# Two-layer transformer kernel: packed inputs, per-group weight loads, start-up order and where the attention scale is applied

A Trainium2 kernel in Tile, reviewed for correctness before it was run.

## The reference

~~~python
import numpy as np
import jax
import jax.numpy as jnp
def _softmax(x, axis=-1):
    return jax.nn.softmax(x, axis=axis)
def _gelu(x):
    return jax.nn.gelu(x, approximate=True)
def _silu(x):
    return jax.nn.silu(x)
def _sigmoid(x):
    return jax.nn.sigmoid(x)
def _layernorm(x, axis=-1, eps=1e-05):
    m = jnp.mean(x, axis=axis, keepdims=True)
    v = jnp.var(x, axis=axis, keepdims=True)
    return (x - m) / jnp.sqrt(v + eps)
def _scatter_add(tgt, idx, src, axis=0):
    return tgt.at[idx].add(src)
def _segment_sum(src, seg, n):
    return jax.ops.segment_sum(src, seg, n)
kernel_name = 'mk_prb_d2_jaxref_r4_e6f30c'
def setup_inputs(seed: int=0):
    np.random.seed(seed)
    _w = jnp.asarray
    def _L0_attn_setup():
        import jax, jax.numpy as jnp
        import numpy as np
        B, S, D = (2, 512, 256)
        H, L = (16, 64)
        ROPE_BASE = 10000.0
        def _rope_tables(seq_len, dim):
            inv_freq = 1.0 / ROPE_BASE ** (2.0 * jnp.arange(0, dim // 2, dtype=jnp.float32) / dim)
            pos = jnp.arange(seq_len, dtype=jnp.float32)
            ang = pos[:, None] * inv_freq[None, :]
            cos = jnp.cos(ang).reshape(1, seq_len, 1, dim // 2)
            sin = jnp.sin(ang).reshape(1, seq_len, 1, dim // 2)
            return (cos, sin)
        def _apply_rope(t, cos, sin):
            tr = t.reshape(*t.shape[:-1], -1, 2)
            x0, x1 = (tr[..., 0], tr[..., 1])
            out = jnp.concatenate([x0 * cos - x1 * sin, x0 * sin + x1 * cos], axis=-1)
            return out.reshape(t.shape)
        key = jax.random.key(seed)
        ks = jax.random.split(key, 5)
        scale = 0.03
        return {'x': jax.random.normal(ks[0], (B, S, D), dtype=jnp.float32), 'Wq': jax.random.normal(ks[1], (D, H * L), dtype=jnp.float32) * scale, 'bq': jnp.zeros((H * L,), dtype=jnp.float32), 'Wk': jax.random.normal(ks[2], (D, H * L), dtype=jnp.float32) * scale, 'bk': jnp.zeros((H * L,), dtype=jnp.float32), 'Wv': jax.random.normal(ks[3], (D, H * L), dtype=jnp.float32) * scale, 'bv': jnp.zeros((H * L,), dtype=jnp.float32), 'Wo': jax.random.normal(ks[4], (H * L, D), dtype=jnp.float32) * scale, 'bo': jnp.zeros((D,), dtype=jnp.float32)}
    _L0_attn_in = _L0_attn_setup()
    def _L0_ffn_setup():
        import jax, jax.numpy as jnp
        import numpy as np
        EPS = 1e-05
        key = jax.random.key(seed)
        kx, kw, kb = jax.random.split(key, 3)
        B, S, K, N = (8, 2048, 256, 256)
        x = jax.random.normal(kx, (B, S, K), dtype=jnp.float32)
        W = jax.random.normal(kw, (N, K), dtype=jnp.float32) * 0.02
        weight_scale = jnp.maximum(jnp.max(jnp.abs(W), axis=1, keepdims=True) / 127.0, EPS)
        weight_int8 = jnp.clip(jnp.round(W / weight_scale), -128, 127).astype(jnp.int8)
        bias = jax.random.normal(kb, (N,), dtype=jnp.float32) * 0.01
        return {'x': x, 'weight_int8': weight_int8, 'weight_scale': weight_scale, 'bias': bias}
    _L0_ffn_in = _L0_ffn_setup()
    def _L1_attn_setup():
        import jax, jax.numpy as jnp
        import numpy as np
        B, N, D, K = (2, 1024, 256, 64)
        key = jax.random.key(seed)
        k1, k2, k3 = jax.random.split(key, 3)
        return {'x': jax.random.normal(k1, (B, N, D), dtype=jnp.float32), 'compare_left': jax.random.normal(k2, (D, K), dtype=jnp.float32) * 0.05, 'compare_right': jax.random.normal(k3, (D, K), dtype=jnp.float32) * 0.05, 'threshold': jnp.zeros((1,), dtype=jnp.float32), 'gate_bias': jnp.zeros((1,), dtype=jnp.float32)}
    _L1_attn_in = _L1_attn_setup()
    def _L1_ffn_setup():
        import jax, jax.numpy as jnp
        import numpy as np
        DIM = 256
        def _reference_tuple_inner(x, W_r, W_k, W_v, mu_r, mu_k):
            B, T, C = x.shape
            x_prev = jnp.concatenate([jnp.zeros((B, 1, C), x.dtype), x[:, :-1, :]], axis=1)
            xr = mu_r * x + (1.0 - mu_r) * x_prev
            xk = mu_k * x + (1.0 - mu_k) * x_prev
            r = jax.nn.sigmoid(jnp.einsum('btc,dc->btd', xr, W_r))
            k = jnp.einsum('btc,dc->btd', xk, W_k)
            k_act = jnp.square(jax.nn.relu(k))
            out = r * jnp.einsum('btc,dc->btd', k_act, W_v)
            new_state = x[:, -1, :]
            return (out, new_state)
        key = jax.random.key(seed)
        ks = jax.random.split(key, 6)
        B, T, C = (8, 512, DIM)
        x = jax.random.normal(ks[0], (B, T, C), dtype=jnp.float32)
        s = 1.0 / np.sqrt(C)
        W_r = jax.random.uniform(ks[1], (C, C), jnp.float32, -s, s)
        W_k = jax.random.uniform(ks[2], (C, C), jnp.float32, -s, s)
        W_v = jax.random.uniform(ks[3], (C, C), jnp.float32, -s, s)
        mu_r = jax.random.uniform(ks[4], (C,), jnp.float32)
        mu_k = jax.random.uniform(ks[5], (C,), jnp.float32)
        return {'x': x, 'W_r': W_r, 'W_k': W_k, 'W_v': W_v, 'mu_r': mu_r, 'mu_k': mu_k}
    _L1_ffn_in = _L1_ffn_setup()
    _d = {'L0_attn_x': _L0_attn_in['x'], 'L0_attn_Wq': _L0_attn_in['Wq'], 'L0_attn_bq': _L0_attn_in['bq'], 'L0_attn_Wk': _L0_attn_in['Wk'], 'L0_attn_bk': _L0_attn_in['bk'], 'L0_attn_Wv': _L0_attn_in['Wv'], 'L0_attn_bv': _L0_attn_in['bv'], 'L0_attn_Wo': _L0_attn_in['Wo'], 'L0_attn_bo': _L0_attn_in['bo'], 'L0_ffn_weight_int8': _L0_ffn_in['weight_int8'], 'L0_ffn_weight_scale': _L0_ffn_in['weight_scale'], 'L0_ffn_bias': _L0_ffn_in['bias'], 'L1_attn_compare_left': _L1_attn_in['compare_left'], 'L1_attn_compare_right': _L1_attn_in['compare_right'], 'L1_attn_threshold': _L1_attn_in['threshold'], 'L1_attn_gate_bias': _L1_attn_in['gate_bias'], 'L1_ffn_W_r': _L1_ffn_in['W_r'], 'L1_ffn_W_k': _L1_ffn_in['W_k'], 'L1_ffn_W_v': _L1_ffn_in['W_v'], 'L1_ffn_mu_r': _L1_ffn_in['mu_r'], 'L1_ffn_mu_k': _L1_ffn_in['mu_k']}
    _x0 = _d['L0_attn_x']
    _d['L0_attn_x'] = jax.random.normal(jax.random.fold_in(jax.random.key(seed), 1), (8, 512, 256), dtype=_x0.dtype)
    del _x0
    return _d
def reference(L0_attn_x, L0_attn_Wq, L0_attn_bq, L0_attn_Wk, L0_attn_bk, L0_attn_Wv, L0_attn_bv, L0_attn_Wo, L0_attn_bo, L0_ffn_weight_int8, L0_ffn_weight_scale, L0_ffn_bias, L1_attn_compare_left, L1_attn_compare_right, L1_attn_threshold, L1_attn_gate_bias, L1_ffn_W_r, L1_ffn_W_k, L1_ffn_W_v, L1_ffn_mu_r, L1_ffn_mu_k):
    def _L0_attn_ref(x, Wq, bq, Wk, bk, Wv, bv, Wo, bo):
        import jax, jax.numpy as jnp
        import numpy as np
        B, S, D = (2, 512, 256)
        H, L = (16, 64)
        ROPE_BASE = 10000.0
        def _rope_tables(seq_len, dim):
            inv_freq = 1.0 / ROPE_BASE ** (2.0 * jnp.arange(0, dim // 2, dtype=jnp.float32) / dim)
            pos = jnp.arange(seq_len, dtype=jnp.float32)
            ang = pos[:, None] * inv_freq[None, :]
            cos = jnp.cos(ang).reshape(1, seq_len, 1, dim // 2)
            sin = jnp.sin(ang).reshape(1, seq_len, 1, dim // 2)
            return (cos, sin)
        def _apply_rope(t, cos, sin):
            tr = t.reshape(*t.shape[:-1], -1, 2)
            x0, x1 = (tr[..., 0], tr[..., 1])
            out = jnp.concatenate([x0 * cos - x1 * sin, x0 * sin + x1 * cos], axis=-1)
            return out.reshape(t.shape)
        b, s, _ = x.shape
        q = (x @ Wq + bq).reshape(b, s, H, L)
        k = (x @ Wk + bk).reshape(b, s, H, L)
        v = (x @ Wv + bv).reshape(b, s, H, L)
        cos, sin = _rope_tables(s, L)
        q = _apply_rope(q, cos, sin)
        k = _apply_rope(k, cos, sin)
        q = jnp.transpose(q, (0, 2, 1, 3))
        k = jnp.transpose(k, (0, 2, 1, 3))
        v = jnp.transpose(v, (0, 2, 1, 3))
        scores = jnp.einsum('bnqd,bnkd->bnqk', q, k) / jnp.sqrt(jnp.float32(L))
        causal = jnp.arange(s)[None, :] <= jnp.arange(s)[:, None]
        scores = jnp.where(causal, scores, -1000000000.0)
        attn = jax.nn.softmax(scores, axis=-1)
        attended = jnp.einsum('bnqk,bnkd->bnqd', attn, v)
        attended = jnp.transpose(attended, (0, 2, 1, 3)).reshape(b, s, H * L)
        return attended @ Wo + bo
    def _L0_ffn_ref(x, weight_int8, weight_scale, bias):
        import jax, jax.numpy as jnp
        import numpy as np
        EPS = 1e-05
        B, S, K = x.shape
        x2 = x.reshape(-1, K)
        x_scale = jnp.maximum(jnp.abs(x2).max() / 127.0, EPS)
        x_int8 = jnp.clip(jnp.round(x2 / x_scale), -128, 127).astype(jnp.int8)
        acc_i32 = jax.lax.dot_general(x_int8, weight_int8.T, dimension_numbers=(((1,), (0,)), ((), ())), preferred_element_type=jnp.int32)
        out = acc_i32.astype(jnp.float32) * x_scale * weight_scale.T
        out = out + bias
        return out.reshape(B, S, -1)
    def _L1_attn_ref(x, compare_left, compare_right, threshold, gate_bias):
        import jax, jax.numpy as jnp
        import numpy as np
        B, N, D, K = (2, 1024, 256, 64)
        dim = x.shape[-1]
        left = x @ compare_left
        right = x @ compare_right
        comparison = jnp.einsum('bik,bjk->bij', left, right) / jnp.sqrt(jnp.float32(dim))
        mask = (comparison > threshold).astype(x.dtype)
        gated = jax.nn.softmax(comparison + gate_bias, axis=-1)
        return mask * gated @ x
    def _L1_ffn_ref(x, W_r, W_k, W_v, mu_r, mu_k):
        import jax, jax.numpy as jnp
        import numpy as np
        DIM = 256
        def _reference_tuple_inner(x, W_r, W_k, W_v, mu_r, mu_k):
            B, T, C = x.shape
            x_prev = jnp.concatenate([jnp.zeros((B, 1, C), x.dtype), x[:, :-1, :]], axis=1)
            xr = mu_r * x + (1.0 - mu_r) * x_prev
            xk = mu_k * x + (1.0 - mu_k) * x_prev
            r = jax.nn.sigmoid(jnp.einsum('btc,dc->btd', xr, W_r))
            k = jnp.einsum('btc,dc->btd', xk, W_k)
            k_act = jnp.square(jax.nn.relu(k))
            out = r * jnp.einsum('btc,dc->btd', k_act, W_v)
            new_state = x[:, -1, :]
            return (out, new_state)
        return _reference_tuple_inner(x, W_r, W_k, W_v, mu_r, mu_k)[0]
    x = L0_attn_x
    xn = _layernorm(x, axis=-1)
    x = x + _L0_attn_ref(xn, L0_attn_Wq, L0_attn_bq, L0_attn_Wk, L0_attn_bk, L0_attn_Wv, L0_attn_bv, L0_attn_Wo, L0_attn_bo) + _L0_ffn_ref(xn, L0_ffn_weight_int8, L0_ffn_weight_scale, L0_ffn_bias)
    xn = _layernorm(x, axis=-1)
    x = x + _L1_attn_ref(xn, L1_attn_compare_left, L1_attn_compare_right, L1_attn_threshold, L1_attn_gate_bias) + _L1_ffn_ref(xn, L1_ffn_W_r, L1_ffn_W_k, L1_ffn_W_v, L1_ffn_mu_r, L1_ffn_mu_k)
    return x
_drawn_inputs = setup_inputs
def setup_inputs(seed=0):
    import zlib
    import numpy as np
    out = dict(_drawn_inputs(seed))
    spreads = {'L0_attn_bq': (0.0, 0.8),
     'L0_attn_bk': (0.0, 0.8),
     'L0_attn_bv': (0.0, 0.1),
     'L0_attn_bo': (0.0, 0.1)}
    factors = {'L0_attn_Wq': 5.069,
     'L0_attn_Wk': 4.985,
     'L0_ffn_bias': 3.717,
     'L1_ffn_W_r': 3.359,
     'L1_ffn_mu_r': 6.863}
    for name, (base, spread) in spreads.items():
        noise = np.random.default_rng([zlib.crc32(name.encode()), seed]).standard_normal(out[name].shape)
        drawn = base * np.exp(spread * noise) if base else spread * noise
        out[name] = jnp.asarray(drawn.astype(out[name].dtype))
    for name, factor in factors.items():
        out[name] = (out[name] * factor).astype(out[name].dtype)
    return out
~~~

## The kernel before

This version passed the check below.

~~~python
from contextlib import ExitStack
import concourse.bass as bass
import concourse.tile as tile
from concourse import bass_isa, mybir
from concourse.masks import make_causal_mask, make_identity
from concourse._compat import with_exitstack
F32 = mybir.dt.float32
BF16 = mybir.dt.bfloat16
I8 = mybir.dt.int8
AF = mybir.ActivationFunctionType
ALU = mybir.AluOpType
AX = mybir.AxisListType
PSUM = bass.MemoryType.PSUM
P = 128
B, S, D = 8, 512, 256
H, L = 16, 64
NT = S // P
NK = D // P
NG = H // 4
NP = H // 2
KC = 64
LN_EPS = 1e-5
Q_EPS = 1e-5
MASKED = 1e9
BIG = 3.0e38
Q_AT = (0, P, 3 * P, 6 * P)
K_AT = (0, 4 * P, 8 * P, 7 * P)
PACKED = 10 * P
ROUND = 12582912.0
@with_exitstack
def two_layers(
    ctx: ExitStack, tc, x, Wq, bq, Wk, bk, Wv, bv, Wo, bo, w8, wscale, fbias,
    cl, cr, thr, gbias, Wr, Wkk, Wvv, mu_r, mu_k, cos, sin, out,
):
    nc = tc.nc
    const = ctx.enter_context(tc.tile_pool(name="const", bufs=1))
    big = ctx.enter_context(tc.tile_pool(name="big", bufs=B + 1))
    small = ctx.enter_context(tc.tile_pool(name="small", bufs=8))
    xpool = ctx.enter_context(tc.tile_pool(name="xpool", bufs=2))
    ps = ctx.enter_context(tc.tile_pool(name="ps", bufs=8, space=PSUM))
    def bank(name):
        return ps.tile([P, S], F32, tag="b", name=name)
    def load_x(b):
        t = xpool.tile([P, NT, D], F32, tag="x", name=f"x_{b}")
        nc.sync.dma_start(t, x[b].rearrange("(t p) c -> p t c", p=P))
        return t
    x_first = load_x(0)
    ident = const.tile([P, P], F32, name="ident")
    make_identity(nc, ident)
    cmask = const.tile([P, S], F32, name="cmask")
    nc.gpsimd.memset(cmask[:, : S - P], 0.0)
    make_causal_mask(nc, cmask[:, S - P :], mask_val=MASKED)
    mhalf = const.tile([P, NT], F32, name="mhalf")
    nc.gpsimd.memset(mhalf, -0.5)
    crl = const.tile([P, NK, 2 * KC], F32, name="crl")
    w2 = const.tile([P, 3, NK, D], F32, name="w2")
    mus = const.tile([P, 2, NK], F32, name="mus")
    nmus = const.tile([P, 2, NK], F32, name="nmus")
    tg = const.tile([P, 2], F32, name="tg")
    def load_second():
        nc.scalar.dma_start(crl[:, :, :KC], cl.rearrange("(k p) n -> p k n", p=P))
        nc.scalar.dma_start(crl[:, :, KC:], cr.rearrange("(k p) n -> p k n", p=P))
        nc.vector.tensor_scalar(crl[:, :, :KC], crl[:, :, :KC], 1.0 / D**0.5, None, ALU.mult)
        for j, w in enumerate((Wr, Wkk, Wvv)):
            nc.scalar.dma_start(w2[:, j], w.rearrange("(k p) n -> p k n", p=P))
        nc.scalar.dma_start(mus[:, 0, :], mu_r)
        nc.scalar.dma_start(mus[:, 1, :], mu_k)
        nc.scalar.dma_start(tg[:, 0:1], thr.to_broadcast([P, 1]))
        nc.scalar.dma_start(tg[:, 1:2], gbias.to_broadcast([P, 1]))
        nc.vector.tensor_scalar(nmus, mus, -1.0, 1.0, ALU.mult, ALU.add)
    def normalise(src, dst, name):
        st = small.tile([P, NT, 6], F32, tag="st", name=f"st_{name}", bufs=2)
        mv = small.tile([P, NT, 2], F32, tag="mv", name=f"mv_{name}", bufs=2)
        for t in range(NT):
            nc.vector.bn_stats(st[:, t, :], src[:, t, :])
        for t in range(NT):
            nc.vector.bn_aggr(mv[:, t, :], st[:, t, :])
        ve = small.tile([P, NT], F32, tag="ve", name=f"ve_{name}", bufs=2)
        nc.vector.tensor_scalar(ve, mv[:, :, 1], LN_EPS, None, ALU.add)
        rstd = small.tile([P, NT], F32, tag="rstd", name=f"rstd_{name}", bufs=2)
        nc.gpsimd.tensor_tensor(rstd, ve, mhalf, ALU.pow)
        for t in range(NT):
            nc.vector.tensor_scalar(
                dst[:, t, :], src[:, t, :], mv[:, t, 0:1], rstd[:, t : t + 1],
                ALU.subtract, ALU.mult,
            )
    x1s = {}
    with ExitStack() as c0:
        def pool(name, bufs, **kw):
            return c0.enter_context(tc.tile_pool(name=name, bufs=bufs, **kw))
        wp = pool("w0", 1)
        work = pool("work", 2)
        qk = pool("qk", 4)
        prob = pool("prob", 2)
        attp = pool("att", NP + 3)
        wqkv = [wp.tile([P, NK, H * L], F32, name=f"w{n}") for n in "qkv"]
        bqk = wp.tile([P, 2, 2 * NG], F32, name="bqk")
        cs = wp.tile([P, 2, S], F32, name="cs")
        bvt = wp.tile([P, NP], F32, name="bvt")
        wo = wp.tile([P, NP, D], F32, name="wo")
        w8i = wp.tile([P, NK, D // 4], mybir.dt.int32, name="w8i")
        w8b = wp.tile([P, NK, D], BF16, name="w8b")
        wsc = wp.tile([P, 2, D], F32, name="wsc")
        bob = wp.tile([P, 2, D], F32, name="bob")
        nc.scalar.dma_start(bqk[:, 0, :], bq)
        nc.scalar.dma_start(bqk[:, 1, :], bk)
        for t, w in zip(wqkv, (Wq, Wk, Wv)):
            nc.scalar.dma_start(t, w.rearrange("(k p) n -> p k n", p=P))
        nc.scalar.dma_start(cs[:, 0, :], cos)
        nc.scalar.dma_start(cs[:, 1, :], sin)
        nc.scalar.dma_start(bvt, bv)
        qscale = -1.0 / L**0.5
        nc.vector.tensor_scalar(wqkv[0], wqkv[0], qscale, None, ALU.mult)
        nc.vector.tensor_scalar(bqk[:, 0, :], bqk[:, 0, :], qscale, None, ALU.mult)
        def load_rest():
            nc.scalar.dma_start(wo, Wo.rearrange("(c p) n -> p c n", p=P))
            nc.scalar.dma_start(w8i, w8.rearrange("(k p) n -> p k n", p=P))
            nc.vector.tensor_copy(w8b, w8i.bitcast(I8))
            for j in range(2):
                nc.scalar.dma_start(wsc[:, j, :], wscale.to_broadcast([P, D]))
            fb = work.tile([P, D], F32, tag="fb", name="fb", bufs=1)
            nc.scalar.dma_start(fb, fbias.to_broadcast([P, D]))
            nc.scalar.dma_start(bob[:, 0, :], bo.to_broadcast([P, D]))
            nc.gpsimd.tensor_tensor(bob[:, 0, :], bob[:, 0, :], fb, ALU.add)
            nc.gpsimd.tensor_copy(bob[:, 1, :], bob[:, 0, :])
        xnT = {}
        amax = wp.tile([P, B], F32, name="amax")
        def prepare(b):
            xt = x_first if b == 0 else load_x(b)
            xn = work.tile([P, NT, D], F32, tag="xn", name=f"xn_{b}", bufs=1)
            normalise(xt, xn, f"a{b}")
            nc.vector.tensor_reduce(
                amax[:, b : b + 1], xn, AX.XY, ALU.max, apply_absolute_value=True
            )
            xnT[b] = big.tile([P, NK, S], F32, tag="big", name=f"xnT_{b}")
            for k in range(NK):
                pb = bank(f"pxt_{b}_{k}")
                for t in range(NT):
                    nc.tensor.transpose(
                        pb[:, bass.ts(t, P)], xn[:, t, bass.ts(k, P)], ident
                    )
                nc.scalar.copy(xnT[b][:, k, :], pb)
        xs = wp.tile([P, 2], F32, name="xs")
        def scale_of_x():
            m = small.tile([P, 1], F32, tag="m", name="m", bufs=1)
            nc.vector.tensor_reduce(m, amax, AX.X, ALU.max)
            g = small.tile([P, 1], F32, tag="g", name="g", bufs=1)
            nc.gpsimd.partition_all_reduce(g, m, P, bass_isa.ReduceOp.max)
            nc.vector.tensor_scalar(xs[:, 0:1], g, 1.0 / 127.0, Q_EPS, ALU.mult, ALU.max)
            nc.vector.reciprocal(xs[:, 1:2], xs[:, 0:1])
        xqs = {}
        def quantise(b):
            r = work.tile([P, NK, S], F32, tag="r", name=f"r_{b}", bufs=1)
            nc.vector.tensor_scalar(r, xnT[b], xs[:, 1:2], ROUND, ALU.mult, ALU.add)
            xq = work.tile([P, NK, S], BF16, tag="xq", name=f"xq_{b}", bufs=1)
            nc.vector.tensor_scalar(xq, r, -ROUND, -128.0, ALU.add, ALU.max)
            nc.vector.tensor_scalar(xq, xq, 127.0, None, ALU.min)
            xqs[b] = xq
            x1s[b] = big.tile([P, NT, D], F32, tag="big", name=f"x1_{b}")
            xqs[b, "x"] = load_x(b)
        atts = {}
        def finish(b, half):
            xq, xt = xqs[b], xqs[b, "x"]
            acc = bank(f"acc_{b}_{half}").rearrange("p (j n) -> p j n", j=2)
            for j in range(2):
                tok = bass.ts(2 * half + j, P)
                for k in range(NK):
                    nc.tensor.matmul(
                        acc[:, j, :], xq[:, k, tok], w8b[:, k, :],
                        start=(k == 0), stop=(k == NK - 1),
                    )
            u = work.tile([P, 2, D], F32, tag="u", name=f"u_{b}_{half}", bufs=1)
            nc.vector.scalar_tensor_tensor(u, acc, xs[:, 0:1], wsc, ALU.mult, ALU.mult)
            v = work.tile([P, 2, D], F32, tag="v", name=f"v_{b}_{half}", bufs=1)
            nc.gpsimd.tensor_tensor(v, xt[:, 2 * half : 2 * half + 2, :], bob, ALU.add)
            nc.gpsimd.tensor_tensor(u, u, v, ALU.add)
            pw = bank(f"pw_{b}_{half}").rearrange("p (j n) -> p j n", j=2)
            for j in range(2):
                tok = bass.ts(2 * half + j, P)
                for p in range(NP):
                    nc.tensor.matmul(
                        pw[:, j, :], atts[b, p][:, tok], wo[:, p, :],
                        start=(p == 0), stop=(p == NP - 1),
                    )
            nc.vector.tensor_tensor(
                x1s[b][:, 2 * half : 2 * half + 2, :], pw, u, ALU.add
            )
        qT, kT, vs = {}, {}, {}
        def project_qk(b, g, which):
            w = wqkv[which]
            halves = []
            for t in range(2):
                pb = bank(f"pq_{b}_{g}_{which}_{t}")
                for k in range(NK):
                    nc.tensor.matmul(
                        pb, w[:, k, bass.ts(2 * g + t, P)], xnT[b][:, k, :],
                        start=(k == 0), stop=(k == NK - 1),
                    )
                halves.append(pb)
            prods = []
            for t in range(2):
                bias = bqk[:, which, 2 * g + t : 2 * g + t + 1]
                for f in range(2):
                    r = work.tile([P, S], F32, tag="rp", name=f"rp_{b}_{g}_{which}_{t}{f}", bufs=4)
                    nc.vector.scalar_tensor_tensor(
                        r, halves[t], bias, cs[:, f, :], ALU.add, ALU.mult
                    )
                    prods.append(r)
            ec, es, oc, os_ = prods
            turned = []
            for t, (a, c, op) in enumerate(((ec, os_, ALU.subtract), (es, oc, ALU.add))):
                o = work.tile([P, S], F32, tag="ro", name=f"ro_{b}_{g}_{which}_{t}", bufs=3)
                nc.gpsimd.tensor_tensor(o, a, c, op)
                turned.append(o)
            pair = [
                qk.tile([P, S], F32, tag="qT" if which == 0 else "kT", name=f"qk_{b}_{g}_{which}_{pr}")
                for pr in range(2)
            ]
            for t in range(2):
                for hh in range(4):
                    at = (hh % 2) * L + t * 32
                    nc.sync.dma_start(
                        pair[hh // 2][at : at + 32, :], turned[t][hh * 32 : hh * 32 + 32, :]
                    )
            (qT if which == 0 else kT)[b, g] = pair
        def project_v(b, g, half):
            if half == 0:
                vs[b, g] = qk.tile([P, NT, 4 * L], F32, tag="v", name=f"v_{b}_{g}", bufs=3)
            pb = bank(f"pv_{b}_{g}_{half}").rearrange("p (j n) -> p j n", j=2)
            for j in range(2):
                for k in range(NK):
                    nc.tensor.matmul(
                        pb[:, j, :], xnT[b][:, k, bass.ts(2 * half + j, P)],
                        wqkv[2][:, k, bass.ts(g, 4 * L)],
                        start=(k == 0), stop=(k == NK - 1),
                    )
            nc.scalar.copy(vs[b, g][:, 2 * half : 2 * half + 2, :], pb)
        probs, pts = {}, {}
        def scores(b, g, pr):
            pt = prob.tile([P, 2, PACKED], F32, tag="p", name=f"p_{b}_{g}_{pr}")
            nm = small.tile([P, 8], F32, tag="nm8", name=f"nm_{b}_{g}_{pr}", bufs=3)
            sm = small.tile([P, 8], F32, tag="sm8", name=f"sm_{b}_{g}_{pr}", bufs=3)
            rs = small.tile([P, 8], F32, tag="rs8", name=f"rs_{b}_{g}_{pr}", bufs=3)
            sc = {}
            for what, blocks in (("a", (3,)), ("b", (2, 0)), ("c", (1,))):
                banks = [bank(f"sc_{b}_{g}_{pr}_{what}{e}") for e in range(2)]
                at = 0
                for i in blocks:
                    n = (i + 1) * P
                    for e in range(2):
                        rows = slice(e * L, e * L + L)
                        sc[i, e] = banks[e][:, at : at + n]
                        nc.tensor.matmul(
                            sc[i, e], qT[b, g][pr][rows, bass.ts(i, P)],
                            kT[b, g][pr][rows, :n], start=True, stop=True,
                        )
                    at += n
            units = [(i, e) for i in (3, 2, 0, 1) for e in range(2)]
            for c, (i, e) in enumerate(units):
                n = (i + 1) * P
                p = pt[:, e, Q_AT[i] : Q_AT[i] + n]
                nc.vector.tensor_tensor_reduce(
                    p, sc[i, e], cmask[:, S - n :], 1.0, BIG, ALU.add, ALU.min, nm[:, c : c + 1]
                )
                nc.scalar.activation(
                    p, p, AF.Exp, bias=nm[:, c : c + 1], scale=-1.0, accum_out=sm[:, c : c + 1]
                )
            nc.vector.reciprocal(rs, sm)
            for c, (i, e) in enumerate(units):
                p = pt[:, e, Q_AT[i] : Q_AT[i] + (i + 1) * P]
                nc.gpsimd.tensor_scalar(p, p, rs[:, c : c + 1], 1.0, ALU.mult, ALU.mult)
            probs[b, g, pr] = pt
        def turn(b, g, pr):
            p = probs.pop((b, g, pr))
            t = prob.tile([P, 2, PACKED], F32, tag="pt", name=f"pt_{b}_{g}_{pr}", bufs=1)
            def block(dst, e, i, j):
                at = Q_AT[i] + j * P
                nc.tensor.transpose(dst, p[:, e, at : at + P], ident)
            for e in range(2):
                tr = bank(f"tr_{b}_{g}_{pr}_0{e}")
                for i in range(NT):
                    block(tr[:, bass.ts(i, P)], e, i, 0)
                nc.scalar.copy(t[:, e, : 4 * P], tr)
            for e in range(2):
                tr = bank(f"tr_{b}_{g}_{pr}_1{e}")
                for n, (i, j) in enumerate(((1, 1), (2, 1), (3, 1), (3, 3))):
                    block(tr[:, bass.ts(n, P)], e, i, j)
                if e == 0:
                    nc.scalar.copy(t[:, e, 4 * P : 8 * P], tr)
                else:
                    nc.vector.tensor_copy(t[:, e, 4 * P : 8 * P], tr)
            tr = bank(f"tr_{b}_{g}_{pr}_2")
            for e in range(2):
                for n, i in enumerate((2, 3)):
                    block(tr[:, bass.ts(2 * e + n, P)], e, i, 2)
            nc.vector.tensor_copy(t[:, :, 8 * P :], tr.rearrange("p (e n) -> p e n", e=2))
            pts[b, g, pr] = t
        def weigh(b, g, pr):
            t = pts.pop((b, g, pr))
            av = bank(f"av_{b}_{g}_{pr}")
            for j in range(NT):
                for e in range(2):
                    nc.tensor.matmul(
                        av[e * L : e * L + L, j * P :],
                        vs[b, g][:, j, bass.ts(2 * pr + e, L)],
                        t[:, e, K_AT[j] : K_AT[j] + S - j * P],
                        start=(j == 0), stop=(j == NT - 1),
                    )
            p = 2 * g + pr
            at = attp.tile([P, S], F32, tag="att", name=f"att_{b}_{p}")
            nc.vector.tensor_scalar(at, av, bvt[:, p : p + 1], None, ALU.add)
            atts[b, p] = at
        prepare(0)
        project_qk(0, 0, 0)
        project_qk(0, 0, 1)
        project_v(0, 0, 0)
        project_v(0, 0, 1)
        load_rest()
        load_second()
        pairs = [(b, g, pr) for b in range(B) for g in range(NG) for pr in range(2)]
        last = len(pairs) - 1
        for n in range(last + 3):
            b, k = divmod(n, NP)
            if n <= last:
                scores(*pairs[n])
            if n >= 2:
                weigh(*pairs[n - 2])
            ahead = n // 2 + 1
            if ahead < B * NG:
                nb, ng = divmod(ahead, NG)
                if n % 2 == 0:
                    if b == 0 and n + 1 < B:
                        prepare(n + 1)
                    project_qk(nb, ng, 0)
                    project_qk(nb, ng, 1)
                else:
                    if b == 0 and n + 1 < B:
                        prepare(n + 1)
                    project_v(nb, ng, 0)
                    project_v(nb, ng, 1)
            if 1 <= n <= last + 1:
                turn(*pairs[n - 1])
            if 1 <= b < B:
                if k == 2:
                    if b == 1:
                        scale_of_x()
                    quantise(b - 1)
                elif k in (3, 4):
                    finish(b - 1, k - 3)
        quantise(B - 1)
        finish(B - 1, 0)
        finish(B - 1, 1)
    with ExitStack() as c1:
        def pool(name, bufs, **kw):
            return c1.enter_context(tc.tile_pool(name=name, bufs=bufs, **kw))
        act = pool("act", 2)
        xns, xts, mixed, lr, pcs, sums = {}, {}, {}, {}, {}, {}
        def norm(b):
            xns[b] = act.tile([P, NT, D], F32, tag="xn", name=f"yn_{b}", bufs=3)
            normalise(x1s[b], xns[b], f"b{b}")
        def start(b):
            xn = xns[b]
            xt = act.tile([P, NK, S + 1], F32, tag="xt", name=f"yt_{b}")
            nc.vector.memset(xt[:, :, 0:1], 0.0)
            for k in range(NK):
                pb = bank(f"pyt_{b}_{k}")
                for t in range(NT):
                    nc.tensor.transpose(
                        pb[:, bass.ts(t, P)], xn[:, t, bass.ts(k, P)], ident
                    )
                nc.scalar.copy(xt[:, k, 1:], pb)
            xts[b] = xt
            pb = bank(f"plr_{b}")
            for k in range(NK):
                nc.tensor.matmul(
                    pb, crl[:, k, :], xt[:, k, 1:], start=(k == 0), stop=(k == NK - 1)
                )
            one = act.tile([P, S], F32, tag="lr", name=f"lr_{b}")
            nc.scalar.copy(one, pb)
            two = act.tile([P, S], F32, tag="rl", name=f"rl_{b}")
            nc.sync.dma_start(two[:KC, :], one[KC:, :])
            nc.sync.dma_start(two[KC:, :], one[:KC, :])
            lr[b] = one, two
        def mix(b):
            xt, mixed[b] = xts[b], []
            for s in (1, 0):
                mx = act.tile([P, NK, S], F32, tag=f"mix{s}", name=f"mix_{b}_{s}")
                for k in range(NK):
                    nc.scalar.activation(
                        mx[:, k, :], xt[:, k, :S], AF.Copy, scale=nmus[:, s, k : k + 1]
                    )
                    nc.vector.scalar_tensor_tensor(
                        mx[:, k, :], xt[:, k, 1:], mus[:, s, k : k + 1], mx[:, k, :],
                        ALU.mult, ALU.add,
                    )
                mixed[b].append(mx)
        def compare(b):
            one, two = lr.pop(b)
            es = act.tile([P, NT, S], F32, tag="e", name=f"e_{b}")
            nm = small.tile([P, NT], F32, tag="nm4", name=f"nm4_{b}", bufs=2)
            nb = small.tile([P, NT], F32, tag="nb4", name=f"nb4_{b}", bufs=2)
            sm = small.tile([P, NT], F32, tag="sm4", name=f"sm4_{b}", bufs=2)
            rs = small.tile([P, NT], F32, tag="rs4", name=f"rs4_{b}", bufs=2)
            cs_ = [bank(f"c_{b}_{i}") for i in range(NT)]
            for i in range(NT):
                left, right = (one, two) if i % 2 == 0 else (two, one)
                rows = slice(i % 2 * KC, i % 2 * KC + KC)
                nc.tensor.matmul(
                    cs_[i], left[rows, bass.ts(i, P)], right[rows, :], start=True, stop=True
                )
            for i, c in enumerate(cs_):
                nc.vector.tensor_reduce(nm[:, i : i + 1], c, AX.X, ALU.max, negate=True)
                if i % 2:
                    two_ = slice(i - 1, i + 1)
                    nc.vector.tensor_scalar(
                        nb[:, two_], nm[:, two_], tg[:, 1:2], tg[:, 1:2], ALU.subtract, ALU.add
                    )
            for i, c in enumerate(cs_):
                e = es[:, i, :]
                nc.scalar.activation(
                    e, c, AF.Exp, bias=nb[:, i : i + 1], accum_out=sm[:, i : i + 1]
                )
                nc.vector.scalar_tensor_tensor(
                    e, c, tg[:, 0:1], e, ALU.is_gt, ALU.mult
                )
            nc.vector.reciprocal(rs, sm)
            pcs[b], sums[b] = es, rs
        def gate_and_key(b):
            xk, xr = mixed.pop(b)
            kk = act.tile([P, NK, S], F32, tag="kk", name=f"kk_{b}")
            for m in range(NK):
                pb = bank(f"pk_{b}_{m}")
                for k in range(NK):
                    nc.tensor.matmul(
                        pb, w2[:, 1, k, bass.ts(m, P)], xk[:, k, :],
                        start=(k == 0), stop=(k == NK - 1),
                    )
                nc.scalar.activation(kk[:, m, :], pb, AF.Relu)
                nc.gpsimd.tensor_tensor(kk[:, m, :], kk[:, m, :], kk[:, m, :], ALU.mult)
            r = act.tile([P, NT, D], F32, tag="r", name=f"gate_{b}")
            for half in range(2):
                pb = bank(f"pg_{b}_{half}").rearrange("p (j n) -> p j n", j=2)
                for j in range(2):
                    for k in range(NK):
                        nc.tensor.matmul(
                            pb[:, j, :], xr[:, k, bass.ts(2 * half + j, P)], w2[:, 0, k, :],
                            start=(k == 0), stop=(k == NK - 1),
                        )
                nc.scalar.activation(r[:, 2 * half : 2 * half + 2, :], pb, AF.Sigmoid)
            return r, kk
        def value(b, r, kk):
            x1 = x1s[b]
            for half in range(2):
                rows = slice(2 * half, 2 * half + 2)
                pb = bank(f"pvv_{b}_{half}").rearrange("p (j n) -> p j n", j=2)
                for j in range(2):
                    for k in range(NK):
                        nc.tensor.matmul(
                            pb[:, j, :], kk[:, k, bass.ts(2 * half + j, P)], w2[:, 2, k, :],
                            start=(k == 0), stop=(k == NK - 1),
                        )
                nc.vector.tensor_tensor(r[:, rows, :], pb, r[:, rows, :], ALU.mult)
                nc.gpsimd.tensor_tensor(r[:, rows, :], r[:, rows, :], x1[:, rows, :], ALU.add)
        def end(b, r):
            es, rs, xn = pcs.pop(b), sums.pop(b), xns.pop(b)
            y = act.tile([P, NT, D], F32, tag="y", name=f"y_{b}")
            pt = act.tile([P, NT, NT, P], F32, tag="ptc", name=f"ptc_{b}")
            for i in range(NT):
                tr = bank(f"trc_{b}_{i}").rearrange("p (m n) -> p m n", m=NT)
                for m in range(NT):
                    nc.tensor.transpose(tr[:, m, :], es[:, i, bass.ts(m, P)], ident)
                if i % 2 == 0:
                    nc.scalar.copy(pt[:, i], tr)
                else:
                    nc.vector.tensor_copy(pt[:, i], tr)
            for half in range(2):
                po = bank(f"po_{b}_{half}").rearrange("p (j n) -> p j n", j=2)
                for j in range(2):
                    for m in range(NT):
                        nc.tensor.matmul(
                            po[:, j, :], pt[:, 2 * half + j, m, :], xn[:, m, :],
                            start=(m == 0), stop=(m == NT - 1),
                        )
                for j in range(2):
                    i = 2 * half + j
                    nc.vector.scalar_tensor_tensor(
                        y[:, i, :], po[:, j, :], rs[:, i : i + 1], r[:, i, :],
                        ALU.mult, ALU.add,
                    )
            nc.sync.dma_start(out[b].rearrange("(t p) c -> p t c", p=P), y)
        norm(0)
        start(0)
        mix(0)
        norm(1)
        for b in range(B):
            compare(b)
            r, kk = gate_and_key(b)
            if b + 1 < B:
                start(b + 1)
            value(b, r, kk)
            if b + 1 < B:
                mix(b + 1)
            if b + 2 < B:
                norm(b + 2)
            end(b, r)
def _layouts(i):
    import numpy as np
    def heads(a, n):
        a = np.asarray(a).reshape(n, NG, 4, L // 2, 2)
        return a.transpose(0, 1, 4, 2, 3).reshape(n, H * L)
    def cols(a):
        return np.asarray(a).reshape(-1, P).T
    angle = np.arange(S, dtype=np.float32)[None, :] * (
        np.float32(1.0)
        / np.float32(10000.0) ** (np.float32(2.0) * np.arange(L // 2, dtype=np.float32) / np.float32(L))
    )[:, None]
    return {
        "x": i["L0_attn_x"],
        "Wq": heads(i["L0_attn_Wq"], D), "bq": cols(heads(i["L0_attn_bq"], 1)),
        "Wk": heads(i["L0_attn_Wk"], D), "bk": cols(heads(i["L0_attn_bk"], 1)),
        "Wv": i["L0_attn_Wv"], "bv": cols(i["L0_attn_bv"]),
        "Wo": i["L0_attn_Wo"], "bo": np.asarray(i["L0_attn_bo"]).reshape(1, D),
        "w8": np.ascontiguousarray(np.asarray(i["L0_ffn_weight_int8"]).T).view(np.int32),
        "wscale": np.asarray(i["L0_ffn_weight_scale"]).reshape(1, D),
        "fbias": np.asarray(i["L0_ffn_bias"]).reshape(1, D),
        "cl": i["L1_attn_compare_left"], "cr": i["L1_attn_compare_right"],
        "thr": np.asarray(i["L1_attn_threshold"]).reshape(1, 1),
        "gbias": np.asarray(i["L1_attn_gate_bias"]).reshape(1, 1),
        "Wr": np.asarray(i["L1_ffn_W_r"]).T, "Wkk": np.asarray(i["L1_ffn_W_k"]).T,
        "Wvv": np.asarray(i["L1_ffn_W_v"]).T,
        "mu_r": cols(i["L1_ffn_mu_r"]), "mu_k": cols(i["L1_ffn_mu_k"]),
        "cos": np.tile(np.cos(angle), (4, 1)), "sin": np.tile(np.sin(angle), (4, 1)),
    }
def kernel(**inputs):
    import numpy as np
    import concourse.bacc as bacc
    from concourse.bass_utils import run_bass_kernel_spmd
    nc = bacc.Bacc("TRN2", target_bir_lowering=False, num_devices=1)
    arrays, args = {}, []
    for name, a in _layouts(inputs).items():
        a = np.ascontiguousarray(a)
        arrays[f"in_{name}"] = a
        args.append(
            nc.dram_tensor(f"in_{name}", a.shape, mybir.dt.from_np(a.dtype), kind="ExternalInput").ap()
        )
    args.append(nc.dram_tensor("out_0", (B, S, D), F32, kind="ExternalOutput").ap())
    with tile.TileContext(nc) as tc, tc.manual_schedule(engines={mybir.EngineType.PE}):
        two_layers(tc, *args)
    r = run_bass_kernel_spmd(nc, [arrays], core_ids=[0])
    return r.results[0]["out_0"]
~~~

## The change

The change shortens the start of the kernel. Q/K/V weights arrive head group by head group, small constants are packed into a few DRAM arrays, and the second input block is fetched early. The softmax scale moves out of the weights into the masked row reduction, so no vector pass over the query weights is needed before the first projection. Normalisation runs one block ahead of its transposes, Q/K projections run a step earlier than before, and selected loads and vector operations are pinned in program order so that they do not delay the attention pipeline.

~~~diff
--- before.py
+++ after.py
@@ -20,18 +20,19 @@
 NP = H // 2
 KC = 64
 LN_EPS = 1e-5
 Q_EPS = 1e-5
-MASKED = 1e9
+MASKED = -8e9
 BIG = 3.0e38
 Q_AT = (0, P, 3 * P, 6 * P)
 K_AT = (0, 4 * P, 8 * P, 7 * P)
 PACKED = 10 * P
+BIAS = 2 * S
+TURNS = BIAS + 3 * NP
 ROUND = 12582912.0
 @with_exitstack
 def two_layers(
-    ctx: ExitStack, tc, x, Wq, bq, Wk, bk, Wv, bv, Wo, bo, w8, wscale, fbias,
-    cl, cr, thr, gbias, Wr, Wkk, Wvv, mu_r, mu_k, cos, sin, out,
+    ctx: ExitStack, tc, x, turns, Wq, Wk, Wv, Wo, w8, rows, sides, second, gates, out,
 ):
     nc = tc.nc
     const = ctx.enter_context(tc.tile_pool(name="const", bufs=1))
     big = ctx.enter_context(tc.tile_pool(name="big", bufs=B + 1))
@@ -43,9 +44,23 @@
     def load_x(b):
         t = xpool.tile([P, NT, D], F32, tag="x", name=f"x_{b}")
         nc.sync.dma_start(t, x[b].rearrange("(t p) c -> p t c", p=P))
         return t
-    x_first = load_x(0)
+    cs = const.tile([P, TURNS], F32, name="cs")
+    wqkv = [const.tile([P, NG, NK, 4 * L], F32, name=f"w{n}") for n in "qkv"]
+    def load_group(which, g, n=1):
+        nc.scalar.dma_start(wqkv[which][:, g : g + n], (Wq, Wk, Wv)[which][:, g : g + n])
+    x_next = [load_x(0)]
+    load_group(0, 0)
+    load_group(1, 0)
+    nc.sync.dma_start(cs, turns)
+    load_group(2, 0)
+    load_group(0, 1)
+    load_group(1, 1)
+    x_next.append(load_x(1))
+    load_group(2, 1)
+    for which in range(3):
+        load_group(which, 2, 2)
     ident = const.tile([P, P], F32, name="ident")
     make_identity(nc, ident)
     cmask = const.tile([P, S], F32, name="cmask")
     nc.gpsimd.memset(cmask[:, : S - P], 0.0)
@@ -53,27 +68,32 @@
     mhalf = const.tile([P, NT], F32, name="mhalf")
     nc.gpsimd.memset(mhalf, -0.5)
     crl = const.tile([P, NK, 2 * KC], F32, name="crl")
     w2 = const.tile([P, 3, NK, D], F32, name="w2")
-    mus = const.tile([P, 2, NK], F32, name="mus")
-    nmus = const.tile([P, 2, NK], F32, name="nmus")
-    tg = const.tile([P, 2], F32, name="tg")
+    gs = const.tile([P, 2 * NK + 2], F32, name="gs")
+    nmus = const.tile([P, 2 * NK], F32, name="nmus")
+    tg = gs[:, 2 * NK :]
     def load_second():
-        nc.scalar.dma_start(crl[:, :, :KC], cl.rearrange("(k p) n -> p k n", p=P))
-        nc.scalar.dma_start(crl[:, :, KC:], cr.rearrange("(k p) n -> p k n", p=P))
-        nc.vector.tensor_scalar(crl[:, :, :KC], crl[:, :, :KC], 1.0 / D**0.5, None, ALU.mult)
-        for j, w in enumerate((Wr, Wkk, Wvv)):
-            nc.scalar.dma_start(w2[:, j], w.rearrange("(k p) n -> p k n", p=P))
-        nc.scalar.dma_start(mus[:, 0, :], mu_r)
-        nc.scalar.dma_start(mus[:, 1, :], mu_k)
-        nc.scalar.dma_start(tg[:, 0:1], thr.to_broadcast([P, 1]))
-        nc.scalar.dma_start(tg[:, 1:2], gbias.to_broadcast([P, 1]))
-        nc.vector.tensor_scalar(nmus, mus, -1.0, 1.0, ALU.mult, ALU.add)
-    def normalise(src, dst, name):
+        for dst, src in (
+            (crl, sides.rearrange("(k p) n -> p k n", p=P)),
+            (w2, second.rearrange("j (k p) n -> p j k n", p=P)),
+            (gs, gates),
+        ):
+            tc.keep_in_program_order(nc.scalar.dma_start(dst, src))
+    def spread_second():
+        tc.keep_in_program_order(
+            nc.vector.tensor_scalar(crl[:, :, :KC], crl[:, :, :KC], 1.0 / D**0.5, None, ALU.mult)
+        )
+        tc.keep_in_program_order(
+            nc.vector.tensor_scalar(nmus, gs[:, : 2 * NK], -1.0, 1.0, ALU.mult, ALU.add)
+        )
+    def normalise(src, dst, name, pin=False):
         st = small.tile([P, NT, 6], F32, tag="st", name=f"st_{name}", bufs=2)
         mv = small.tile([P, NT, 2], F32, tag="mv", name=f"mv_{name}", bufs=2)
         for t in range(NT):
-            nc.vector.bn_stats(st[:, t, :], src[:, t, :])
+            i = nc.vector.bn_stats(st[:, t, :], src[:, t, :])
+            if pin:
+                tc.keep_in_program_order(i)
         for t in range(NT):
             nc.vector.bn_aggr(mv[:, t, :], st[:, t, :])
         ve = small.tile([P, NT], F32, tag="ve", name=f"ve_{name}", bufs=2)
         nc.vector.tensor_scalar(ve, mv[:, :, 1], LN_EPS, None, ALU.add)
@@ -92,55 +112,52 @@
         work = pool("work", 2)
         qk = pool("qk", 4)
         prob = pool("prob", 2)
         attp = pool("att", NP + 3)
-        wqkv = [wp.tile([P, NK, H * L], F32, name=f"w{n}") for n in "qkv"]
-        bqk = wp.tile([P, 2, 2 * NG], F32, name="bqk")
-        cs = wp.tile([P, 2, S], F32, name="cs")
-        bvt = wp.tile([P, NP], F32, name="bvt")
         wo = wp.tile([P, NP, D], F32, name="wo")
         w8i = wp.tile([P, NK, D // 4], mybir.dt.int32, name="w8i")
         w8b = wp.tile([P, NK, D], BF16, name="w8b")
+        rw = wp.tile([P, 3, D], F32, name="rw")
         wsc = wp.tile([P, 2, D], F32, name="wsc")
         bob = wp.tile([P, 2, D], F32, name="bob")
-        nc.scalar.dma_start(bqk[:, 0, :], bq)
-        nc.scalar.dma_start(bqk[:, 1, :], bk)
-        for t, w in zip(wqkv, (Wq, Wk, Wv)):
-            nc.scalar.dma_start(t, w.rearrange("(k p) n -> p k n", p=P))
-        nc.scalar.dma_start(cs[:, 0, :], cos)
-        nc.scalar.dma_start(cs[:, 1, :], sin)
-        nc.scalar.dma_start(bvt, bv)
-        qscale = -1.0 / L**0.5
-        nc.vector.tensor_scalar(wqkv[0], wqkv[0], qscale, None, ALU.mult)
-        nc.vector.tensor_scalar(bqk[:, 0, :], bqk[:, 0, :], qscale, None, ALU.mult)
         def load_rest():
-            nc.scalar.dma_start(wo, Wo.rearrange("(c p) n -> p c n", p=P))
-            nc.scalar.dma_start(w8i, w8.rearrange("(k p) n -> p k n", p=P))
-            nc.vector.tensor_copy(w8b, w8i.bitcast(I8))
+            for dst, src in (
+                (wo, Wo.rearrange("(c p) n -> p c n", p=P)),
+                (w8i, w8.rearrange("(k p) n -> p k n", p=P)),
+                (rw, rows.to_broadcast([P, 3 * D]).rearrange("p (r n) -> p r n", r=3)),
+            ):
+                tc.keep_in_program_order(nc.scalar.dma_start(dst, src))
+        def spread_rest():
+            tc.keep_in_program_order(nc.vector.tensor_copy(w8b, w8i.bitcast(I8)))
             for j in range(2):
-                nc.scalar.dma_start(wsc[:, j, :], wscale.to_broadcast([P, D]))
-            fb = work.tile([P, D], F32, tag="fb", name="fb", bufs=1)
-            nc.scalar.dma_start(fb, fbias.to_broadcast([P, D]))
-            nc.scalar.dma_start(bob[:, 0, :], bo.to_broadcast([P, D]))
-            nc.gpsimd.tensor_tensor(bob[:, 0, :], bob[:, 0, :], fb, ALU.add)
-            nc.gpsimd.tensor_copy(bob[:, 1, :], bob[:, 0, :])
+                tc.keep_in_program_order(nc.gpsimd.tensor_copy(wsc[:, j, :], rw[:, 0, :]))
+                tc.keep_in_program_order(
+                    nc.gpsimd.tensor_tensor(bob[:, j, :], rw[:, 1, :], rw[:, 2, :], ALU.add)
+                )
         xnT = {}
         amax = wp.tile([P, B], F32, name="amax")
+        normed = {}
         def prepare(b):
-            xt = x_first if b == 0 else load_x(b)
-            xn = work.tile([P, NT, D], F32, tag="xn", name=f"xn_{b}", bufs=1)
-            normalise(xt, xn, f"a{b}")
-            nc.vector.tensor_reduce(
-                amax[:, b : b + 1], xn, AX.XY, ALU.max, apply_absolute_value=True
-            )
+            xt = x_next.pop(0)
+            if 1 <= b < B - 1:
+                x_next.append(load_x(b + 1))
+            normed[b] = work.tile([P, NT, D], F32, tag="xn", name=f"xn_{b}", bufs=1)
+            normalise(xt, normed[b], f"a{b}", pin=True)
+        def transpose_x(b):
+            xn = normed.pop(b)
             xnT[b] = big.tile([P, NK, S], F32, tag="big", name=f"xnT_{b}")
             for k in range(NK):
                 pb = bank(f"pxt_{b}_{k}")
                 for t in range(NT):
                     nc.tensor.transpose(
                         pb[:, bass.ts(t, P)], xn[:, t, bass.ts(k, P)], ident
                     )
                 nc.scalar.copy(xnT[b][:, k, :], pb)
+            tc.keep_in_program_order(
+                nc.vector.tensor_reduce(
+                    amax[:, b : b + 1], xn, AX.XY, ALU.max, apply_absolute_value=True
+                )
+            )
         xs = wp.tile([P, 2], F32, name="xs")
         def scale_of_x():
             m = small.tile([P, 1], F32, tag="m", name="m", bufs=1)
             nc.vector.tensor_reduce(m, amax, AX.X, ALU.max)
@@ -192,19 +209,20 @@
             for t in range(2):
                 pb = bank(f"pq_{b}_{g}_{which}_{t}")
                 for k in range(NK):
                     nc.tensor.matmul(
-                        pb, w[:, k, bass.ts(2 * g + t, P)], xnT[b][:, k, :],
+                        pb, w[:, g, k, bass.ts(t, P)], xnT[b][:, k, :],
                         start=(k == 0), stop=(k == NK - 1),
                     )
                 halves.append(pb)
             prods = []
             for t in range(2):
-                bias = bqk[:, which, 2 * g + t : 2 * g + t + 1]
+                at = BIAS + which * NP + 2 * g + t
+                bias = cs[:, at : at + 1]
                 for f in range(2):
                     r = work.tile([P, S], F32, tag="rp", name=f"rp_{b}_{g}_{which}_{t}{f}", bufs=4)
                     nc.vector.scalar_tensor_tensor(
-                        r, halves[t], bias, cs[:, f, :], ALU.add, ALU.mult
+                        r, halves[t], bias, cs[:, bass.ts(f, S)], ALU.add, ALU.mult
                     )
                     prods.append(r)
             ec, es, oc, os_ = prods
             turned = []
@@ -230,9 +248,9 @@
             for j in range(2):
                 for k in range(NK):
                     nc.tensor.matmul(
                         pb[:, j, :], xnT[b][:, k, bass.ts(2 * half + j, P)],
-                        wqkv[2][:, k, bass.ts(g, 4 * L)],
+                        wqkv[2][:, g, k, :],
                         start=(k == 0), stop=(k == NK - 1),
                     )
             nc.scalar.copy(vs[b, g][:, 2 * half : 2 * half + 2, :], pb)
         probs, pts = {}, {}
@@ -259,9 +277,10 @@
             for c, (i, e) in enumerate(units):
                 n = (i + 1) * P
                 p = pt[:, e, Q_AT[i] : Q_AT[i] + n]
                 nc.vector.tensor_tensor_reduce(
-                    p, sc[i, e], cmask[:, S - n :], 1.0, BIG, ALU.add, ALU.min, nm[:, c : c + 1]
+                    p, sc[i, e], cmask[:, S - n :], -1.0 / L**0.5, BIG, ALU.add, ALU.min,
+                    nm[:, c : c + 1],
                 )
                 nc.scalar.activation(
                     p, p, AF.Exp, bias=nm[:, c : c + 1], scale=-1.0, accum_out=sm[:, c : c + 1]
                 )
@@ -307,38 +326,44 @@
                         start=(j == 0), stop=(j == NT - 1),
                     )
             p = 2 * g + pr
             at = attp.tile([P, S], F32, tag="att", name=f"att_{b}_{p}")
-            nc.vector.tensor_scalar(at, av, bvt[:, p : p + 1], None, ALU.add)
+            bv = BIAS + 2 * NP + p
+            nc.vector.tensor_scalar(at, av, cs[:, bv : bv + 1], None, ALU.add)
             atts[b, p] = at
         prepare(0)
+        transpose_x(0)
         project_qk(0, 0, 0)
         project_qk(0, 0, 1)
+        prepare(1)
         project_v(0, 0, 0)
         project_v(0, 0, 1)
-        load_rest()
-        load_second()
+        project_qk(0, 1, 0)
+        project_qk(0, 1, 1)
         pairs = [(b, g, pr) for b in range(B) for g in range(NG) for pr in range(2)]
         last = len(pairs) - 1
         for n in range(last + 3):
             b, k = divmod(n, NP)
             if n <= last:
                 scores(*pairs[n])
             if n >= 2:
                 weigh(*pairs[n - 2])
-            ahead = n // 2 + 1
+            if b == 0 and n + 1 < B:
+                transpose_x(n + 1)
+                if n + 2 < B:
+                    prepare(n + 2)
+            ahead = n // 2 + 1 if n % 2 == 0 else (n + 3) // 2
             if ahead < B * NG:
                 nb, ng = divmod(ahead, NG)
-                if n % 2 == 0:
-                    if b == 0 and n + 1 < B:
-                        prepare(n + 1)
-                    project_qk(nb, ng, 0)
-                    project_qk(nb, ng, 1)
-                else:
-                    if b == 0 and n + 1 < B:
-                        prepare(n + 1)
-                    project_v(nb, ng, 0)
-                    project_v(nb, ng, 1)
+                for i in range(2):
+                    (project_v if n % 2 == 0 else project_qk)(nb, ng, i)
+            if n == 2:
+                load_rest()
+            elif n == 4:
+                load_second()
+            elif n == 7:
+                spread_rest()
+                spread_second()
             if 1 <= n <= last + 1:
                 turn(*pairs[n - 1])
             if 1 <= b < B:
                 if k == 2:
@@ -386,12 +411,12 @@
             for s in (1, 0):
                 mx = act.tile([P, NK, S], F32, tag=f"mix{s}", name=f"mix_{b}_{s}")
                 for k in range(NK):
                     nc.scalar.activation(
-                        mx[:, k, :], xt[:, k, :S], AF.Copy, scale=nmus[:, s, k : k + 1]
+                        mx[:, k, :], xt[:, k, :S], AF.Copy, scale=nmus[:, s * NK + k : s * NK + k + 1]
                     )
                     nc.vector.scalar_tensor_tensor(
-                        mx[:, k, :], xt[:, k, 1:], mus[:, s, k : k + 1], mx[:, k, :],
+                        mx[:, k, :], xt[:, k, 1:], gs[:, s * NK + k : s * NK + k + 1], mx[:, k, :],
                         ALU.mult, ALU.add,
                     )
                 mixed[b].append(mx)
         def compare(b):
@@ -504,33 +529,42 @@
                 norm(b + 2)
             end(b, r)
 def _layouts(i):
     import numpy as np
+    def groups(a):
+        return np.asarray(a).reshape(NK, P, NG, 4 * L).transpose(1, 2, 0, 3)
     def heads(a, n):
         a = np.asarray(a).reshape(n, NG, 4, L // 2, 2)
         return a.transpose(0, 1, 4, 2, 3).reshape(n, H * L)
     def cols(a):
         return np.asarray(a).reshape(-1, P).T
+    def side(names, axis):
+        return np.concatenate([np.asarray(i[n]) for n in names], axis=axis)
     angle = np.arange(S, dtype=np.float32)[None, :] * (
         np.float32(1.0)
         / np.float32(10000.0) ** (np.float32(2.0) * np.arange(L // 2, dtype=np.float32) / np.float32(L))
     )[:, None]
     return {
         "x": i["L0_attn_x"],
-        "Wq": heads(i["L0_attn_Wq"], D), "bq": cols(heads(i["L0_attn_bq"], 1)),
-        "Wk": heads(i["L0_attn_Wk"], D), "bk": cols(heads(i["L0_attn_bk"], 1)),
-        "Wv": i["L0_attn_Wv"], "bv": cols(i["L0_attn_bv"]),
-        "Wo": i["L0_attn_Wo"], "bo": np.asarray(i["L0_attn_bo"]).reshape(1, D),
+        "turns": np.concatenate(
+            [np.tile(np.cos(angle), (4, 1)), np.tile(np.sin(angle), (4, 1)),
+             cols(heads(i["L0_attn_bq"], 1)), cols(heads(i["L0_attn_bk"], 1)), cols(i["L0_attn_bv"])],
+            axis=1,
+        ),
+        "Wq": groups(heads(i["L0_attn_Wq"], D)), "Wk": groups(heads(i["L0_attn_Wk"], D)),
+        "Wv": groups(i["L0_attn_Wv"]), "Wo": i["L0_attn_Wo"],
         "w8": np.ascontiguousarray(np.asarray(i["L0_ffn_weight_int8"]).T).view(np.int32),
-        "wscale": np.asarray(i["L0_ffn_weight_scale"]).reshape(1, D),
-        "fbias": np.asarray(i["L0_ffn_bias"]).reshape(1, D),
-        "cl": i["L1_attn_compare_left"], "cr": i["L1_attn_compare_right"],
-        "thr": np.asarray(i["L1_attn_threshold"]).reshape(1, 1),
-        "gbias": np.asarray(i["L1_attn_gate_bias"]).reshape(1, 1),
-        "Wr": np.asarray(i["L1_ffn_W_r"]).T, "Wkk": np.asarray(i["L1_ffn_W_k"]).T,
-        "Wvv": np.asarray(i["L1_ffn_W_v"]).T,
-        "mu_r": cols(i["L1_ffn_mu_r"]), "mu_k": cols(i["L1_ffn_mu_k"]),
-        "cos": np.tile(np.cos(angle), (4, 1)), "sin": np.tile(np.sin(angle), (4, 1)),
+        "rows": np.concatenate(
+            [np.asarray(i[n]).reshape(1, D) for n in ("L0_ffn_weight_scale", "L0_ffn_bias", "L0_attn_bo")],
+            axis=1,
+        ),
+        "sides": side(("L1_attn_compare_left", "L1_attn_compare_right"), 1),
+        "second": np.stack([np.asarray(i[f"L1_ffn_W_{n}"]).T for n in "rkv"]),
+        "gates": np.concatenate(
+            [cols(i["L1_ffn_mu_r"]), cols(i["L1_ffn_mu_k"]),
+             np.tile(side(("L1_attn_threshold", "L1_attn_gate_bias"), 0).reshape(1, 2), (P, 1))],
+            axis=1,
+        ),
     }
 def kernel(**inputs):
     import numpy as np
     import concourse.bacc as bacc
~~~

## The check

The check is the build for the chip, then a run in the instruction-level simulator with its race detector on. The run must end, and the outputs must be finite and agree with the reference within bounds. The ways it can end:

A. it passes
B. a data race: two accesses to the same memory (SBUF, PSUM or DRAM) that nothing orders, a PSUM bank conflict among them
C. a semaphore race: a wait that different increments can meet, or an increment or clear that is not ordered with a wait and can change what the wait sees
D. deadlock or hang: instructions wait on each other for ever, whether the build finds the cycle, the simulator stops, or the run times out
E. NaN or inf turns up in an output or on the way
F. wrong values: finite, but they differ from the reference by more than the check allows
G. a read of memory that was never written or still holds another tile's data, or an access out of bounds
H. the build refuses the kernel: no space, an operand or instruction that the hardware rules do not allow, or a check of the builder such as low-precision accumulation
I. the chip stops the program with an error

## The review, before the run

**SBUF space.** This deserves the least trust, because the margin is thin. Bytes per partition while the first layer's pools are open:
- `const` is 38592, now holding `wqkv` (24576) and `cs` (1048 × 4 = 4192).
- `big` is 9 × 4096 = 36864, `small` is 992 with 32-byte padding, and `xpool` is 8192.
- `wp` is 16960, including the new `rw` (3072). `work` is 28672 without `fb`.
- `qk` is 28672, `prob` is 30720 and `att` is 22528.

The sum is 212192. The Trainium skill's SBUF page gives about 208 KiB usable, which is 212992. The previous version needed 210176. It fits with roughly 800 bytes left, unless hidden constants take more. The second layer needs about 187 KB even though `wqkv` now stays alive.

**Scale and mask.** `wqkv[0]` and the query bias are no longer multiplied by −1/8. The reduction now takes `-1.0 / L**0.5` with `MASKED = -8e9`. If the scale follows op0, visible entries become −s/8 and masked entries +1e9, exactly as before. The minimum is still the negated row maximum, and `scale=-1.0` in the Exp still fits. The factor is a power of two, so rounding does not change. Scaling `in0` alone would break this, but the choice of −8e9 suits only scale-after-add.

**Layouts.**
- `groups` gives [P, NG, NK, 256]. `w[:, g, k, bass.ts(t, P)]` is old column block 2g+t, and `wqkv[2][:, g, k, :]` is the old 256-wide group.
- Turn columns: cos 0–511, sin 512–1023, then bq, bk and bv at 1024, 1032 and 1040. `BIAS + which * NP + 2 * g + t` and `BIAS + 2 * NP + p` match.
- `gates` holds mu_r, mu_k, threshold and gate bias. `s * NK + k` and `tg = gs[:, 2 * NK :]` match.
- `second` is stacked r, k, v, as `w2` expects. Its j and k strides merge, so the DMA pattern is simple.
- `rows` is scale, fbias, bo. Dictionary order equals parameter order.

**Input blocks.** `x_next` starts with x_0 and x_1. `prepare(b)` for b = 1..6 loads b+1, so x_7 is present for `prepare(7)`. There are two slots: x_{b+1} takes the slot of x_{b-1}, whose reads come earlier in program order. `xn` has one slot, and each `prepare(b+1)` follows `transpose_x(b)`, which holds all readers of xn_b, the amax reduction included. All eight amax columns exist by n = 6, and `scale_of_x` runs at n = 10.

**Projection schedule.**
- QK group m ≥ 2 is made at n = 2m−3 and used at 2m and 2m+1. Groups 0 and 1 are made before the loop.
- Each of the qT and kT tags has four slots, or two groups. Group m overwrites group m−2, whose last reader is `scores` at 2m−3, emitted earlier in that same trip.
- V group m is made at n = 2m−2 and read at 2m+2 and 2m+3. Three slots reuse group m−3, last read at 2m−3.
- V groups 1..31 run at n = 0..60 and QK groups 2..31 at n = 1..59. None is missing or repeated.
- xnT of block 1 exists from n = 0, before its first use at n = 5.

**Banks, atts, big.** PE stays in program order over eight banks. `scores` holds at most six, and `turn` and the projections fewer. Eleven `att` slots still cover `finish(b, 1)`. `big` holds eight xnT and one x1; later x1 tiles reuse blocks already quantised.

**Pinned instructions.** Program order satisfies every slot release checked above, so pinning adds no cycle. The loads at n = 2 and 4 have fresh slots. The spreads at n = 7 follow them and precede `finish(0, 0)` at n = 11. What remains is trust in the `keep_in_program_order` call itself.

**Races and uninitialised reads.** Group loads write disjoint regions of tracked tiles. Every column of `cs`, `gs`, `rw`, `wsc` and `bob` is written before use, and Tile supplies the waits.

Chances: A 85%, B 1%, C 1%, D 3%, E 1%, F 3%, G 1%, H 5%, I 0%.

Forecast: A.

## The result

The version passed the check. It also gave the right result on a Trainium2 chip.

## Why

**Scale and mask.** The old code multiplied `wqkv[0]` and the query bias by `qscale`, then added a mask of +1e9. The new code calls the reduction with `-1.0 / L**0.5` and sets `MASKED = -8e9`.
- If the scale follows the add, a visible entry is −s/8 and a masked one is −8e9 · −1/8 = +1e9, as before.
- −8e9 is exact in fp32, and 1/8 is a power of two, so rounding does not shift.
- If the scale touched only the scores, −8e9 would win the `ALU.min` in every row that has a masked key, and masked keys would take all the weight there. The passing run rules that reading out. The version before could not show it, because its scale was 1.0.
- Leaving `MASKED = 1e9` would have made the masked entries −1.25e8, with the same wrong winner (not run).

**SBUF space.** The pools open in the first layer add up to 212192 bytes per partition. The Trainium skill's page "SBUF — State Buffer" gives about 208 KiB usable, or 212992. The build accepted it. Dropping `fb` returned 1024 bytes and `rw` took 3072. Keeping `fb` as well would pass that figure by about 224 bytes (not run).

**Packed columns.** `turns` holds cos, sin, bq, bk and bv at columns 0, 512, 1024, 1032 and 1040. `at = BIAS + which * NP + 2 * g + t` and `bv = BIAS + 2 * NP + p` hit them. `groups` puts row k·128+p of a head group at `[p, g, k]`, which is what `w[:, g, k, bass.ts(t, P)]` reads. A stride of NG instead of NP for `which` would give keys part of the query bias: finite but wrong values (not run).

**The input queue.** `x_next` starts with blocks 0 and 1. `if 1 <= b < B - 1` makes prepare(1) to prepare(6) load blocks 2 to 7. With `0 <= b`, block 1 would be loaded twice, and prepare(2) would normalise block 1 again (not run). Each new load takes the slot of a block whose `prepare` stands earlier in the code.

**One `xn` slot.** In code order `transpose_x(n + 1)` comes before `prepare(n + 2)`. All readers of the old tile, the pinned amax reduction included, therefore precede the writer that needs its slot. All eight `amax` columns exist by n = 6, and `scale_of_x` stands at n = 10.

**Earlier Q/K projection.** Group m is projected at n = 2m−3. Its tiles reuse the slots of group m−2, last read by `scores` of pair 2m−3. That call stands at the top of the same trip, ahead of the projection. One trip earlier, the DMAs that fill the second tile of the pair would wait for a `scores` that comes later in the code. Whether that would only stall or would stop the kernel is not shown.

**V tiles.** Group m is made at n = 2m−2. With three slots it replaces group m−3, last read by `weigh` at n = 2m−3.

**Late loads.** `load_rest` stands at n = 2, `load_second` at n = 4 and both spreads at n = 7. The first reader in `finish(0, 0)` stands at n = 11. Each destination has its own slot, so a load waits for no release.

**Not settled.** No run leaves a single part out, so the pass supports the whole and not each argument apart. The bodies of `keep_in_program_order` and `make_causal_mask` are not printed; the result shows only that these uses work. No timing is shown, so whether the start became shorter is open.

## On a chip

A simulator pass alone leaves open what depends on real engine and DMA timing, and on the PSUM bits an earlier kernel left; the page "PSUM — Partial Sum Buffer" says these persist within a process. In the code every accumulation group opens with a matmul whose `start` is set, so stale bits should not matter. The chip run reported here gave the right result, but nothing shown says how many runs that was.

## The review in hindsight

The forecast was right. One step it rested on was the count of trips against slots: "Group m overwrites group m−2, whose last reader is `scores` at 2m−3, emitted earlier in that same trip." That is one of the tightest new reuses (the single `xn` slot is another), and the order of calls in the loop closes it.

The byte sum was also done in full and named as the place of least trust. The build accepted the kernel; the margin of about 800 bytes is the review's own sum, not a figure the build printed.

On the scale the review stayed conditional, "If the scale follows op0", and argued from the choice of −8e9. That reads purpose out of a constant and is not proof. The run supplied what the code could not, since the earlier call used a scale of 1.0.

On pinning the review gave one general argument, "Program order satisfies every slot release checked above, so pinning adds no cycle". It rests on the slot checks before it, and no cycle appeared.

## What to carry to other kernels

When a scale moves from an operand into a fused mask-and-reduce, rework the mask constant through the new order of operations, sign included, and check which side the min or max then picks. When work is moved earlier in a software pipeline, write the trip of each producer and of the last reader of the slot it reuses; if both fall in one trip, check the order of the calls inside it. When tiles move to a longer-lived pool or staging tiles are added, add up all the pools open at once against usable SBUF.
